# A change to a kernel

A Trainium2 kernel in Tile for eight cores. Each change is traced through the code before it is run; then its result is given, and at the end why.

## The inputs

From the reference program:

~~~python
kernel_name = 'mk_adj_preln_d2_adj_r2_b9e55c'
~~~

The reference program's inputs, by name, type and shape, before any split over the cores:

~~~text
x: bfloat16 [5120, 64]
adj: bfloat16 [5120, 5120]
L0_gnn_W_u: bfloat16 [64, 64]
L0_gnn_diag_u: bfloat16 [2048]
L0_gnn_par_u: bfloat16 [2]
L0_gnn_W_i: bfloat16 [64, 64]
L0_gnn_diag_i: bfloat16 [3072]
L0_gnn_par_i: bfloat16 [2]
L0_gnn_ln_gamma: bfloat16 [64]
L0_gnn_ln_beta: bfloat16 [64]
L1_gnn_W: bfloat16 [64, 128]
~~~

## The kernel

This version passes the check below.

~~~python
import concourse.bass as bass
from concourse import mybir
from concourse.masks import make_identity
BF = mybir.dt.bfloat16
F32 = mybir.dt.float32
ALU = mybir.AluOpType
ACTF = mybir.ActivationFunctionType
AX = mybir.AxisListType
GROUPS = [list(range(8))]
P = 128
NT = 40
EPS = 1e-5
LAT = {("PE", "PE"): 0.0, ("DVE", "DVE"): 0.13, ("ACT", "ACT"): 0.05}
class Plan:
    def __init__(self):
        self.ops = []
    def op(self, engs, deps, fn, prio=0.0, ready=0.0, banks=None, frees=None):
        o = dict(engs=engs, deps=[d for d in deps if d is not None], fn=fn, prio=prio, ready=ready,
                 banks=banks, frees=frees, i=len(self.ops))
        self.ops.append(o)
        return o
    def run(self, banks):
        free = {"PE": 0.0, "DVE": 0.0, "ACT": 0.0}
        pool = {b: 0.0 for b in banks}
        left = list(self.ops)
        while left:
            best = None
            for o in left:
                if any("end" not in d for d in o["deps"]):
                    continue
                if o["banks"] and not any(x in pool for x in o["banks"]):
                    continue
                mine = None
                for eng, dur in o["engs"]:
                    t = max([o["ready"]] + [d["end"] + LAT.get((d["eng"], eng), 0.18 if eng != "NET" else 0.0)
                                            for d in o["deps"]])
                    if o["banks"]:
                        t = max(t, min(pool[x] for x in o["banks"] if x in pool))
                    t = max(t, free.get(eng, 0.0))
                    if mine is None or t + dur < mine[3] + mine[4]:
                        mine = ((t, o["prio"], o["i"]), o, eng, t, dur)
                if best is None or mine[0] < best[0]:
                    best = mine
            _, o, eng, t, dur = best
            o["eng"], o["start"], o["end"] = eng, t, t + dur
            if eng in free:
                free[eng] = t + dur
            if o["banks"]:
                b = min((x for x in o["banks"] if x in pool), key=pool.get)
                del pool[b]
                o["bank"] = b
            if o["frees"]:
                pool[o["frees"]["bank"]] = t + dur + 0.18
            left.remove(o)
        for o in sorted(self.ops, key=lambda o: o["start"]):
            o["fn"](o)
def input_shard_spec():
    mesh = ("core_a", "core_b", "hbm")
    return {"adj": (None, mesh), "x": (mesh, None)}
def kernel(tc, ins, outs):
    nc = tc.nc
    adj, x, out = ins["adj"], ins["x"], outs[0]
    ET = mybir.EngineType
    with (
        tc.sbuf_pool(name="sb", bufs=1) as sb,
        tc.sbuf_pool(name="wk", bufs=3) as wk,
        tc.psum_pool(name="ps", bufs=1) as ps,
    ):
        def bank(i, shape, dt, name):
            return ps.tile(shape, dt, offset=i * 2048, name=name)
        pl = Plan()
        V, S, T_ = nc.vector, nc.scalar, nc.tensor
        dep = mybir.DependencyInfo(mybir.DependencyClass.Sync, mybir.DependencyReason.DATA)
        xo = sb.tile([P, 5, 64], BF, name="xo")
        nc.sync.dma_start(out=xo[:], in_=x.rearrange("(k p) f -> p k f", p=P))
        nat = sb.tile([P, 8, 5, 640], BF, name="nat")
        nv = nat[:].rearrange("p s b (k m) -> p (s b) k m", k=5)
        src = adj.rearrange("(s k p) n -> p s k n", s=8, p=P)
        def load(j, n=1):
            return nc.sync.dma_start(out=nat[:, j // 5, j % 5:j % 5 + n], in_=src[:, j // 5, j % 5:j % 5 + n])
        NE = 13
        par = sb.tile([P, 2], BF, name="par")
        nc.gpsimd.dma_start(out=par[0:64], in_=ins["L0_gnn_par_u"][:].partition_broadcast(64))
        nc.gpsimd.dma_start(out=par[64:128], in_=ins["L0_gnn_par_i"][:].partition_broadcast(64))
        S.preload_act_table(ACTF.Sqrt)
        idb = sb.tile([P, P], BF, name="idb")
        make_identity(nc, idb[:])
        wui = sb.tile([P, 64], BF, name="wui")
        dg = sb.tile([NT, P], BF, name="dg")
        load(0, 3)
        nc.sync.dma_start(out=wui[0:64], in_=ins["L0_gnn_W_u"][:, :])
        nc.sync.dma_start(out=wui[64:128], in_=ins["L0_gnn_W_i"][:, :])
        load(3, 2)
        nc.sync.dma_start(out=dg[0:16], in_=ins["L0_gnn_diag_u"].rearrange("(j p) -> j p", p=P))
        nc.sync.dma_start(out=dg[16:40], in_=ins["L0_gnn_diag_i"].rearrange("(j p) -> j p", p=P))
        load(5, 2)
        load(7)
        for j in range(8, NE):
            load(j)
        w1 = sb.tile([64, P], BF, name="w1")
        nc.gpsimd.dma_start(out=w1[:], in_=ins["L1_gnn_W"][:, :])
        gam = sb.tile([P, 64], BF, name="gam")
        nc.gpsimd.dma_start(out=gam[:], in_=ins["L0_gnn_ln_gamma"][:].partition_broadcast(P))
        bet = sb.tile([P, 64], BF, name="bet")
        nc.gpsimd.dma_start(out=bet[:], in_=ins["L0_gnn_ln_beta"][:].partition_broadcast(P))
        w1t = sb.tile([P, P], BF, name="w1t")
        nc.gpsimd.memset(w1t[:], 0.0)
        tb = sb.tile([P, 5, 65], BF, name="tb")
        nc.gpsimd.memset(tb[:, :, 64:65], 1.0)
        u = sb.tile([P, 5, P], BF, name="u")
        nc.gpsimd.memset(u[:], 0.0)
        epst = sb.tile([P, 1], F32, name="epst")
        V.memset(epst[:], EPS)
        adjT = sb.tile([P, NT, 5, P], BF, name="adjT")
        eall = sb.tile([P, 8, 5, 64], BF, name="eall")
        rcv1 = [sb.tile([P, 8, 65], BF, name=f"rcv1_{b}") for b in range(5)]
        rcv2 = [sb.tile([P, 8, 64], BF, name=f"rcv2_{b}") for b in range(5)]
        fin = [sb.tile([32, 8, 4, 64], BF, name=f"fin_{b}") for b in range(5)]
        bufs = [eall, *rcv1, *rcv2, *fin]
        with (
            tc.manual_schedule(engines={ET.PE, ET.DVE, ET.Activation, ET.SP}),
            tc.collective(replica_groups=GROUPS, shared_outs=[t[:] for t in bufs], sems=17) as cc,
        ):
            def send(dst, srct, sem, **kw):
                inc = cc.remote_dma_broadcast_einops(dst, srct, remote_sem=cc.sems[sem], **kw)
                cc.wait_inc(cc.sems[sem], inc, acquire=[dst])
            def dve(dur, deps, fn, **kw):
                return pl.op([("DVE", dur)], deps, lambda o: fn(), **kw)
            def act(dur, deps, fn, **kw):
                return pl.op([("ACT", dur)], deps, lambda o: fn(), **kw)
            def pe(dur, deps, fn, **kw):
                return pl.op([("PE", dur)], deps, lambda o: fn(), **kw)
            def net(dur, deps, fn, **kw):
                return pl.op([("NET", dur)], deps, lambda o: fn(), **kw)
            def bc(ap):
                return ap.unsqueeze(2).to_broadcast([P, 5, 64])
            zero = sb.tile([P, 512], BF, name="zero")
            V.memset(zero[:], 0.0)
            pid = V.partition_id()
            wu = bank(5, [P, 512], F32, "wu")
            for _ in range(9):
                T_.matmul(wu[:], lhsT=zero[:, 0:P], rhs=zero[:], start=True, stop=True)
            pp = sb.tile([P, 1], F32, name="pp")
            wf = sb.tile([P, 64], F32, name="wf")
            wsum = sb.tile([P, 2], F32, name="wsum")
            wc = sb.tile([P, 64], BF, name="wc")
            w_1 = act(0.35, [], lambda: S.activation(wf[:], wui[:], ACTF.Copy, accum_out=wsum[:, 0:1]), ready=4.1, prio=-8)
            w_2 = act(0.2, [w_1], lambda: S.mul(wsum[:, 1:2], wsum[:, 0:1], -1.0 / 64), prio=-8)
            w_3 = act(0.25, [w_2], lambda: S.activation(wf[:], wf[:], ACTF.Identity, bias=wsum[:, 1:2]), prio=-8)
            w_0 = dve(0.07, [], lambda: V.tensor_mul(pp[:], par[:, 0:1], par[:, 1:2]), ready=5.2, prio=-7)
            w_4 = act(0.25, [w_3, w_0], lambda: S.activation(wc[:], wf[:], ACTF.Copy, scale=pp[:]), prio=-8)
            setup = bank(0, [P, 1024], BF, "setup")
            mu = sb.tile([P, 5, 1], F32, name="mu")
            mo = sb.tile([P, 2, 5], F32, name="mo")
            mask = sb.tile([P, 2, NT], F32, name="mask")
            V.memset(mask[:], 0.0)
            V.memset(mask[:, 0, 0:16], 1.0)
            V.memset(mask[:, 1, 16:40], 1.0)
            V.tensor_copy(mo[:], mask[:, :, bass.ds(pid * 5, 5)])
            d_0 = None
            d_1 = pe(0.06, [], lambda: T_.transpose(setup[:, 0:NT], dg[:], idb[0:NT, 0:NT]), ready=5.3, prio=-9)
            d_2 = dve(0.1, [d_1], lambda: V.tensor_copy(mu[:], setup[:, bass.ds(pid * 5, 5)].unsqueeze(2)), prio=-9)
            bs = sb.tile([P, 5, 6], F32, name="bs")
            mv = sb.tile([P, 5, 2], F32, name="mv")
            sd = sb.tile([P, 5], F32, name="sd")
            r0 = sb.tile([P, 5], F32, name="r0")
            xm = sb.tile([P, 5, 64], F32, name="xm")
            rm = sb.tile([P, 2, 5], F32, name="rm")
            hd = sb.tile([P, 5, 2, 64], BF, name="hd")
            ego = sb.tile([P, 5, 64], F32, name="ego")
            em0 = sb.tile([P, 5], F32, name="em0")
            egoc = sb.tile([P, 5, 64], F32, name="egoc")
            def f_bs():
                for k in range(5):
                    V.bn_stats(bs[:, k, :], xo[:, k, :])
            def f_ba():
                for k in range(5):
                    V.bn_aggr(mv[:, k, :], bs[:, k, :])
            l_1 = dve(0.65, [], f_bs, ready=2.3, prio=-9)
            l_2 = dve(0.4, [l_1], f_ba, prio=-9)
            l_3 = act(0.2, [l_2], lambda: S.activation(sd[:], mv[:, :, 1], ACTF.Sqrt, bias=epst[:]), prio=-9)
            l_4 = dve(0.4, [l_2], lambda: V.tensor_sub(xm[:], xo[:], bc(mv[:, :, 0])), prio=-9)
            l_5 = dve(0.1, [l_3], lambda: V.reciprocal(r0[:], sd[:]), prio=-9)
            l_6 = dve(0.1, [l_5, d_0], lambda: V.tensor_mul(
                rm[:], mo[:], r0[:].unsqueeze(1).to_broadcast([P, 2, 5])), prio=-9)
            HK = ((0, 3), (3, 5))
            def f_hd(h, t):
                a, b = HK[h]
                V.scalar_tensor_tensor(hd[:, a:b, t, :], xm[:, a:b], 0.0,
                                       rm[:, t, a:b].unsqueeze(2).to_broadcast([P, b - a, 64]), ALU.max, ALU.mult)
            l_7 = [[dve(0.27 - 0.07 * h, [l_6, l_4], lambda h=h, t=t: f_hd(h, t), prio=-9) for t in range(2)]
                   for h in range(2)]
            l_8 = dve(0.4, [l_5, l_4, *l_7[1]], lambda: V.scalar_tensor_tensor(
                ego[:], xm[:], 0.0, bc(r0[:]), ALU.max, ALU.mult), prio=-5)
            l_9 = dve(0.4, [l_8], lambda: V.reduce_sum(em0[:], ego[:], AX.X), prio=-5)
            l_10 = dve(0.4, [l_9], lambda: V.scalar_tensor_tensor(
                egoc[:], bc(em0[:]), -1.0 / 64, ego[:], ALU.mult, ALU.add), prio=-5)
            eTs = sb.tile([P, 5, P], BF, name="eTs")
            et = sb.tile([P, 5, 64], F32, name="et")
            eo = [sb.tile([P, b - a, 64], BF, name=f"eo{a}") for a, b in HK]
            ep = {}
            def f_eT(h):
                a, b = HK[h]
                ep["T", h] = bank(7 - 6 * h, [P, b - a, P], BF, f"eT{h}")
                for k in range(a, b):
                    T_.transpose(ep["T", h][:, k - a, :], hd[:, k].rearrange("p t f -> p (t f)"), idb[:])
            def f_eTs(h):
                a, b = HK[h]
                (V.tensor_copy if h else S.copy)(eTs[:, a:b], ep["T", h][:])
            def f_em(h):
                a, b = HK[h]
                ep["e", h] = bank(h, [P, b - a, 64], F32, f"em{h}")
                for k in range(a, b):
                    T_.matmul(ep["e", h][:, k - a, :], lhsT=eTs[:, k, :], rhs=wc[:], start=(k == a), stop=True,
                              skip_group_check=True)
            def f_mu(h):
                a, b = HK[h]
                V.tensor_mul(et[:, a:b], ep["e", h][:], mu[:, a:b].to_broadcast([P, b - a, 64]))
            def f_eo(h):
                a, b = HK[h]
                ep["i", h] = V.tensor_add(eo[h][:], et[:, a:b], egoc[:, a:b])
            def f_eg(h):
                a, b = HK[h]
                send(eall[:, :, a:b, :], eo[h][:], 15 + h, repeat="R p k f -> S p R k f")
                if h:
                    for j in range(NE, NT):
                        ld = load(j)
                        if j == NE:
                            tc.add_manual_dep(ld.ins, ep["i", 1].ins.name, dep,
                                              reason="the gather takes the DMA engines first")
            e_5 = []
            for h in range(2):
                n = 3 - h
                e_1 = pe(0.06 * n, l_7[h], lambda h=h: f_eT(h), prio=-9)
                e_2 = (dve if h else act)(0.3, [e_1], lambda h=h: f_eTs(h), prio=-9)
                e_3 = pe(0.03 * n, [e_2, w_4, d_2], lambda h=h: f_em(h), prio=-9)
                e_4 = dve(0.07 + 0.07 * n, [e_3, d_2], lambda h=h: f_mu(h), prio=-9)
                e_4 = dve(0.07 + 0.07 * n, [e_4, l_10], lambda h=h: f_eo(h), prio=-9)
                e_5.append(net(1.9 + 0.5 * h, [e_4], lambda h=h: f_eg(h)))
            ta = bank(6, [P, 5, 64], F32, "ta")
            def arrive(j):
                return (4.4, 4.4, 4.4, 5.1, 5.1, 6.1, 6.1, 6.6)[j] if j < 8 else 6.6 + 0.497 * (j - 7) + (1.9 if j >= NE else 0.0)
            ptile = {}
            def f_t(o, j):
                pt = ptile[j] = bank(o["bank"], [P, 5, P], BF, f"pt{j}")
                for k in range(5):
                    T_.transpose(pt[:, k, :], nv[:, j, k, :], idb[:])
            def f_tc(o, j):
                if o["eng"] == "DVE":
                    V.tensor_copy(adjT[:, j], ptile[j][:])
                else:
                    S.copy(adjT[:, j], ptile[j][:])
            na = [0]
            def f_a(j):
                for k in range(5):
                    T_.matmul(ta[:, k, :], lhsT=nv[:, j, k, :], rhs=eall[:, j // 5, j % 5, :],
                              start=(na[0] == 0 and k == 0), stop=(na[0] == NT - 1), skip_group_check=True)
                na[0] += 1
            evac, a_ops = {}, []
            for j in range(NT):
                t_op = pl.op([("PE", 0.31)], [], lambda o, j=j: f_t(o, j), ready=arrive(j),
                             banks=(3, 5) if j % 5 == 4 else (2, 3, 4, 5), prio=103.5 if j % 5 == 4 else 50)
                evac[j] = pl.op([("DVE", 0.4), ("ACT", 0.58)], [t_op], lambda o, j=j: f_tc(o, j), prio=-3, frees=t_op)
                a_ops.append(pe(0.16, [e_5[1 if j % 5 > 2 else 0]], lambda j=j: f_a(j), ready=arrive(j), prio=20))
            base = sb.tile([P, 5, 64], F32, name="base")
            def f_base():
                nc.gpsimd.tensor_add(base[:], ego[:], xo[:])
                nc.gpsimd.tensor_add(base[:], base[:], bet[:].unsqueeze(1).to_broadcast([P, 5, 64]))
            def f_w1():
                eT = ep["w"] = bank(7, [P, 1, P], BF, "w1T")
                T_.transpose(eT[0:64, 0, 0:64], w1[:, 0:64], idb[0:64, 0:64])
                T_.transpose(eT[0:64, 0, 64:128], w1[:, 64:128], idb[0:64, 0:64])
            net(0.0, [l_8, e_5[1]], f_base)
            q_1 = pe(0.1, [e_5[1]], f_w1, prio=15)
            q_2 = act(0.2, [q_1], lambda: S.copy(w1t[0:64, :], ep["w"][0:64, 0, :]), prio=12)
            t_1 = [act(0.34, a_ops, lambda: S.copy(tb[:, :, 0:64], ta[:]), prio=-5)]
            x2 = sb.tile([P, 5, 64], F32, name="x2")
            y0 = sb.tile([P, 5, 64], F32, name="y0")
            deg = sb.tile([P, 5], F32, name="deg")
            rdeg = sb.tile([P, 5], F32, name="rdeg")
            g = sb.tile([P, 5, 64], BF, name="g")
            y = sb.tile([P, 5, 64], BF, name="y")
            hps, hss = {}, {}
            def f_b(b, s):
                half, q = divmod(s, 4)
                if q == 0:
                    hps[b, half] = bank((7, 6, 4)[(2 * b + half) % 3], [P, 4, 65], F32, f"hp{b}_{half}")
                for k in range(5):
                    T_.matmul(hps[b, half][:, q, :], lhsT=adjT[:, 5 * s + b, k, :], rhs=tb[:, k, :],
                              start=(q == 0 and k == 0), stop=(k == 4), skip_group_check=True)
            def f_hs(o, b, half):
                if half == 0:
                    hss[b] = sb.tile([P, 8, 65], BF, name=f"hs{b}")
                (V.tensor_copy if o["eng"] == "DVE" else S.copy)(hss[b][:, 4 * half:4 * half + 4, :], hps[b, half][:])
            def f_bsend(b):
                send(rcv1[b][:], hss[b][:], b, rearrange="R p S f -> S p R f")
            bn, b_units, b_evac = {}, [], {}
            for b in range(5):
                units = []
                for s in range(8):
                    d = [*t_1, evac[5 * s + b], *units[-1:]]
                    n = 2 * b + s // 4
                    if n >= 3:
                        d.append(b_evac[divmod(n - 3, 2)])
                    units.append(pe(0.165, d, lambda b=b, s=s: f_b(b, s), prio=100 + b))
                    if s % 4 == 3:
                        b_evac[b, s // 4] = pl.op([("DVE", 0.34)] if (b, s) == (4, 3) else [("ACT", 0.28)], units[-4:],
                                                  lambda o, b=b, half=s // 4: f_hs(o, b, half), prio=-4)
                bn[b] = net(1.25, [b_evac[b, 0], b_evac[b, 1]], lambda b=b: f_bsend(b))
                b_units += units
            cbs, sts, uss, zs, pair = {}, {}, {}, {}, {}
            def f_r(b):
                if b < 3:
                    pair[b] = bank(b, [P, 2, 256], F32, f"cb{b}")
                cb = cbs[b] = pair[b % 3][:, b // 3, :]
                sts[b] = sb.tile([P, 24], F32, name=f"st{b}")
                zs[b] = sb.tile([P, 64], F32, name=f"z{b}")
                uss[b] = sb.tile([P, P], BF, name=f"us{b}")
                for s in range(8):
                    T_.matmul(cb[:, 0:65], lhsT=idb[:], rhs=rcv1[b][:, s, :], start=(s == 0), stop=(s == 7))
            def f_sq(b):
                junk = wk.tile([P, 64], F32, name="junk")
                S.activation(junk[:], cbs[b][:, 0:64], ACTF.Square, accum_out=sts[b][:, 0:1])
            def f_sd(b):
                S.activation(sts[b][:, 1:2], sts[b][:, 0:1], ACTF.Sqrt, bias=epst[:], scale=1.0 / 64)
            def f_z(b):
                V.scalar_tensor_tensor(zs[b][:], cbs[b][:, 0:64], sts[b][:, 2:3], gam[:], ALU.mult, ALU.mult)
            def f_x2(b):
                V.tensor_add(x2[:, b], zs[b][:], base[:, b])
            def f_sd2(b):
                S.activation(sts[b][:, 12:13], sts[b][:, 11:12], ACTF.Sqrt, bias=epst[:])
            def f_u(b):
                V.tensor_scalar(u[:, b, 0:64], x2[:, b], sts[b][:, 10:11], 0.0, ALU.subtract, ALU.max)
            def f_uT(b):
                T_.transpose(cbs[b][:, 0:64].bitcast(BF), u[:, b], idb[:])
            def f_us(b):
                V.tensor_copy(uss[b][:], cbs[b][:, 0:64].bitcast(BF))
            def f_g(b):
                T_.matmul(cbs[b][:, 65:193], lhsT=uss[b][:], rhs=w1t[:], start=True, stop=True)
            def f_gs(b):
                V.tensor_scalar(g[:, b], cbs[b][:, 129:193], sts[b][:, 13:14], None, ALU.mult)
            def f_y0(b):
                V.scalar_tensor_tensor(y0[:, b], cbs[b][:, 65:129], sts[b][:, 13:14], x2[:, b], ALU.mult, ALU.add)
            def f_rd(b):
                S.activation(deg[:, b:b + 1], cbs[b][:, 64:65], ACTF.Copy, bias=1.0)
            gs, done = {}, {}
            for b in range(5):
                b_ = (0, 1, 2, 3, -1)[b]
                r = pe(0.27, [bn[b]], lambda b=b: f_r(b), prio=b_)
                a1 = act(0.2, [r], lambda b=b: f_sq(b), prio=b_)
                a2 = act(0.2, [a1], lambda b=b: f_sd(b), prio=b_)
                a3 = dve(0.07, [a2], lambda b=b: V.reciprocal(sts[b][:, 2:3], sts[b][:, 1:2]), prio=b_)
                a4 = dve(0.2, [a3], lambda b=b: f_z(b), prio=b_)
                a5 = dve(0.14, [a4], lambda b=b: f_x2(b), prio=b_)
                a6 = dve(0.13, [a5], lambda b=b: V.bn_stats(sts[b][:, 4:10], x2[:, b]), prio=b_)
                a7 = dve(0.07, [a6], lambda b=b: V.bn_aggr(sts[b][:, 10:12], sts[b][:, 4:10]), prio=b_)
                a8 = act(0.2, [a7], lambda b=b: f_sd2(b), prio=b_)
                a9 = dve(0.16, [a7], lambda b=b: f_u(b), prio=b_)
                a10 = pe(0.07, [a9], lambda b=b: f_uT(b), prio=b_)
                a11 = dve(0.13, [a10], lambda b=b: f_us(b), prio=b_)
                a12 = dve(0.07, [a8], lambda b=b: V.reciprocal(sts[b][:, 13:14], sts[b][:, 12:13]), prio=b_)
                a13 = pe(0.07, [a11, q_2], lambda b=b: f_g(b), prio=b_)
                gs[b] = dve(0.19, [a13, a12], lambda b=b: f_gs(b), prio=b_)
                a16 = act(0.2, [r], lambda b=b: f_rd(b), prio=40 + b)
                done[b] = [gs[b], a16]
            for b in range(5):
                done[b].append(dve(0.2, [gs[4]], lambda b=b: f_y0(b), prio=30 + b))
            rd = dve(0.1, [d[1] for d in done.values()], lambda: V.reciprocal(rdeg[:], deg[:]), prio=50)
            acc, nss = {}, {}
            def f_c(b, k, s):
                if b not in acc:
                    acc[b] = bank(3 + b, [P, 8, 64], F32, f"acc{b}")
                T_.matmul(acc[b][:, s, :], lhsT=adjT[:, 5 * s + b, k, :], rhs=g[:, k, :],
                          start=(s == 0 and k == 0), stop=(k == 4), skip_group_check=True)
            def f_ns(b):
                (V.tensor_copy if b % 2 else S.copy)(nss[b][:], acc[b][:])
            def f_csend(b):
                send(rcv2[b][:], nss[b][:], 5 + b, rearrange="R p S f -> S p R f")
            order = [(b, k) for k in range(3) for b in range(5)] + [(0, 3), (1, 3), (2, 3), (0, 4), (1, 4), (2, 4)]
            order += [(3, 3), (3, 4), (4, 3), (4, 4)]
            c_units = {b: [] for b in range(5)}
            for n, (b, k) in enumerate(order):
                prev = c_units[b][-8:]
                for s in range(8):
                    d = [gs[k], *([prev[s]] if k else [*b_units, *b_evac.values()])]
                    c_units[b].append(pe(0.033, d, lambda b=b, k=k, s=s: f_c(b, k, s), prio=200 + n))
            ov = out.rearrange("(r k q a) f -> k q r (a f)", r=8, k=5, a=4)
            for b in range(5):
                nss[b] = sb.tile([P, 8, 64], BF, name=f"ns{b}")
            nrs = {}
            def f_nr(b):
                nrs[b] = cbs[b][:, 0:64]
                for s in range(8):
                    T_.matmul(nrs[b], lhsT=idb[:], rhs=rcv2[b][:, s, :], start=(s == 0), stop=(s == 7))
            def f_y(b):
                V.scalar_tensor_tensor(y[:, b], nrs[b], rdeg[:, b:b + 1], y0[:, b], ALU.mult, ALU.add)
            def f_out(b):
                send(fin[b][:], y[:, b], 10 + b, repeat="R (q a) f -> S q R a f", sizes={"q": 32, "a": 4})
                nc.sync.dma_start(out=ov[b], in_=fin[b][:].rearrange("q r a f -> q r (a f)"))
            ys = {}
            for b in range(5):
                e1 = (dve if b % 2 else act)(0.55, c_units[b], lambda b=b: f_ns(b), prio=-3)
                n1 = net(1.25, [e1], lambda b=b: f_csend(b))
                n2 = pe(0.27, [n1, *done[b], rd],
                        lambda b=b: f_nr(b), prio=10 + b)
                ys[b] = [dve(0.2, [n2], lambda b=b: f_y(b), prio=-2)]
                net(1.25, ys[b], lambda b=b: f_out(b))
            pl.run([2, 3, 4, 5])
~~~

## The check

Each version is built for the chip and then run in the instruction-level simulator with its race detector on. The run must end, and the outputs must be finite and agree with the reference within bounds. A version can fail by a data race, a semaphore race, a deadlock, NaN or inf, wrong values, a read of memory that it has not written, or a refusal by the build. The simulator fills memory that was never written with NaN and refuses most reads of bytes that still belong to an earlier tile. Tile gives a tile its slot at its first write; tiles of one tag take their slots in the order in which the code first writes them, while other ready work may be reordered; a deadlock over slots is found when the kernel is built. The race detector takes semaphore waits and drains, with what follows from them, as order. Queue order serves between TensorE's matmuls and transposes, except in the row-tile case below; on another engine it does not order a compute instruction's write after an earlier compute instruction's read, whatever the distance. It also counts as data races, when nothing orders them, two engines on one PSUM bank and 32-partition quadrant, reads included; two matmuls from different row tiles of one tiling mode into one bank and quadrant; and two Pool instructions in which different Q7 cores both read or both write the same 16 partitions, the cores being counted from each operand's start partition. A wait on an engine's compute instruction covers its earlier compute instructions. Most reads of SBUF or PSUM bytes last written under another tensor's name are refused, padding included.

## Change 1, to the kernel above

~~~diff
--- before.py
+++ after.py
@@ -21,7 +21,7 @@
         return o
     def run(self, banks):
         free = {"PE": 0.0, "DVE": 0.0, "ACT": 0.0}
-        pool = {b: 0.0 for b in banks}
+        pool = dict(banks)
         left = list(self.ops)
         while left:
             best = None
@@ -78,21 +78,23 @@
         src = adj.rearrange("(s k p) n -> p s k n", s=8, p=P)
         def load(j, n=1):
             return nc.sync.dma_start(out=nat[:, j // 5, j % 5:j % 5 + n], in_=src[:, j // 5, j % 5:j % 5 + n])
-        NE = 13
+        NE = 10
+        dg = sb.tile([NT, P], BF, name="dg")
+        S.dma_start(out=dg[0:16], in_=ins["L0_gnn_diag_u"].rearrange("(j p) -> j p", p=P))
+        S.dma_start(out=dg[16:40], in_=ins["L0_gnn_diag_i"].rearrange("(j p) -> j p", p=P))
         par = sb.tile([P, 2], BF, name="par")
-        nc.gpsimd.dma_start(out=par[0:64], in_=ins["L0_gnn_par_u"][:].partition_broadcast(64))
-        nc.gpsimd.dma_start(out=par[64:128], in_=ins["L0_gnn_par_i"][:].partition_broadcast(64))
+        S.dma_start(out=par[0:64], in_=ins["L0_gnn_par_u"][:].partition_broadcast(64))
+        S.dma_start(out=par[64:128], in_=ins["L0_gnn_par_i"][:].partition_broadcast(64))
         S.preload_act_table(ACTF.Sqrt)
         idb = sb.tile([P, P], BF, name="idb")
         make_identity(nc, idb[:])
         wui = sb.tile([P, 64], BF, name="wui")
-        dg = sb.tile([NT, P], BF, name="dg")
+        cen = sb.tile([64, 64], BF, name="cen")
+        nc.gpsimd.tensor_scalar(cen[:], idb[0:64, 0:64], 1.0 / 64, None, ALU.subtract)
         load(0, 3)
         nc.sync.dma_start(out=wui[0:64], in_=ins["L0_gnn_W_u"][:, :])
         nc.sync.dma_start(out=wui[64:128], in_=ins["L0_gnn_W_i"][:, :])
         load(3, 2)
-        nc.sync.dma_start(out=dg[0:16], in_=ins["L0_gnn_diag_u"].rearrange("(j p) -> j p", p=P))
-        nc.sync.dma_start(out=dg[16:40], in_=ins["L0_gnn_diag_i"].rearrange("(j p) -> j p", p=P))
         load(5, 2)
         load(7)
         for j in range(8, NE):
@@ -138,7 +140,10 @@
             V.memset(zero[:], 0.0)
             pid = V.partition_id()
             wu = bank(5, [P, 512], F32, "wu")
-            for _ in range(9):
+            setup = bank(0, [P, 1024], BF, "setup")
+            for n in range(9):
+                if n == 6:
+                    T_.transpose(setup[:, 0:NT], dg[:], idb[0:NT, 0:NT])
                 T_.matmul(wu[:], lhsT=zero[:, 0:P], rhs=zero[:], start=True, stop=True)
             pp = sb.tile([P, 1], F32, name="pp")
             wf = sb.tile([P, 64], F32, name="wf")
@@ -147,78 +152,85 @@
             w_1 = act(0.35, [], lambda: S.activation(wf[:], wui[:], ACTF.Copy, accum_out=wsum[:, 0:1]), ready=4.1, prio=-8)
             w_2 = act(0.2, [w_1], lambda: S.mul(wsum[:, 1:2], wsum[:, 0:1], -1.0 / 64), prio=-8)
             w_3 = act(0.25, [w_2], lambda: S.activation(wf[:], wf[:], ACTF.Identity, bias=wsum[:, 1:2]), prio=-8)
-            w_0 = dve(0.07, [], lambda: V.tensor_mul(pp[:], par[:, 0:1], par[:, 1:2]), ready=5.2, prio=-7)
+            w_0 = dve(0.07, [], lambda: V.tensor_mul(pp[:], par[:, 0:1], par[:, 1:2]), ready=3.5, prio=-7)
             w_4 = act(0.25, [w_3, w_0], lambda: S.activation(wc[:], wf[:], ACTF.Copy, scale=pp[:]), prio=-8)
-            setup = bank(0, [P, 1024], BF, "setup")
-            mu = sb.tile([P, 5, 1], F32, name="mu")
-            mo = sb.tile([P, 2, 5], F32, name="mo")
             mask = sb.tile([P, 2, NT], F32, name="mask")
             V.memset(mask[:], 0.0)
             V.memset(mask[:, 0, 0:16], 1.0)
             V.memset(mask[:, 1, 16:40], 1.0)
-            V.tensor_copy(mo[:], mask[:, :, bass.ds(pid * 5, 5)])
-            d_0 = None
-            d_1 = pe(0.06, [], lambda: T_.transpose(setup[:, 0:NT], dg[:], idb[0:NT, 0:NT]), ready=5.3, prio=-9)
-            d_2 = dve(0.1, [d_1], lambda: V.tensor_copy(mu[:], setup[:, bass.ds(pid * 5, 5)].unsqueeze(2)), prio=-9)
+            mo = sb.tile([P, 3, 5], F32, name="mo")
+            V.memset(mo[:], 1.0)
+            V.tensor_copy(mo[:, 0:2, :], mask[:, :, bass.ds(pid * 5, 5)])
+            mud = sb.tile([P, 5], F32, name="mud")
+            d_1 = dve(0.07, [], lambda: V.tensor_copy(mud[:], setup[:, bass.ds(pid * 5, 5)]), ready=3.5, prio=-8)
+            d_2 = dve(0.07, [d_1], lambda: V.tensor_mul(
+                mo[:, 0:2, :], mo[:, 0:2, :], mud[:].unsqueeze(1).to_broadcast([P, 2, 5])), prio=-8)
+            HK = ((0, 3), (3, 5))
             bs = sb.tile([P, 5, 6], F32, name="bs")
-            mv = sb.tile([P, 5, 2], F32, name="mv")
-            sd = sb.tile([P, 5], F32, name="sd")
-            r0 = sb.tile([P, 5], F32, name="r0")
-            xm = sb.tile([P, 5, 64], F32, name="xm")
-            rm = sb.tile([P, 2, 5], F32, name="rm")
-            hd = sb.tile([P, 5, 2, 64], BF, name="hd")
+            mv = [sb.tile([P, b - a, 2], F32, name=f"mv{a}") for a, b in HK]
+            sd = [sb.tile([P, b - a], F32, name=f"sd{a}") for a, b in HK]
+            r0 = [sb.tile([P, b - a], F32, name=f"r0{a}") for a, b in HK]
+            xm = [sb.tile([P, b - a, 64], F32, name=f"xm{a}") for a, b in HK]
+            rm = [sb.tile([P, 3, b - a], F32, name=f"rm{a}") for a, b in HK]
+            hd = [sb.tile([P, b - a, 3, 64], BF, name=f"hd{a}") for a, b in HK]
             ego = sb.tile([P, 5, 64], F32, name="ego")
-            em0 = sb.tile([P, 5], F32, name="em0")
-            egoc = sb.tile([P, 5, 64], F32, name="egoc")
-            def f_bs():
-                for k in range(5):
+            def f_bs(h):
+                for k in range(*HK[h]):
                     V.bn_stats(bs[:, k, :], xo[:, k, :])
-            def f_ba():
-                for k in range(5):
-                    V.bn_aggr(mv[:, k, :], bs[:, k, :])
-            l_1 = dve(0.65, [], f_bs, ready=2.3, prio=-9)
-            l_2 = dve(0.4, [l_1], f_ba, prio=-9)
-            l_3 = act(0.2, [l_2], lambda: S.activation(sd[:], mv[:, :, 1], ACTF.Sqrt, bias=epst[:]), prio=-9)
-            l_4 = dve(0.4, [l_2], lambda: V.tensor_sub(xm[:], xo[:], bc(mv[:, :, 0])), prio=-9)
-            l_5 = dve(0.1, [l_3], lambda: V.reciprocal(r0[:], sd[:]), prio=-9)
-            l_6 = dve(0.1, [l_5, d_0], lambda: V.tensor_mul(
-                rm[:], mo[:], r0[:].unsqueeze(1).to_broadcast([P, 2, 5])), prio=-9)
-            HK = ((0, 3), (3, 5))
+            def f_ba(h):
+                for k in range(*HK[h]):
+                    V.bn_aggr(mv[h][:, k - HK[h][0], :], bs[:, k, :])
+            def f_xm(h):
+                a, b = HK[h]
+                V.tensor_sub(xm[h][:], xo[:, a:b], mv[h][:, :, 0:1].to_broadcast([P, b - a, 64]))
+            def f_rm(h):
+                a, b = HK[h]
+                V.tensor_mul(rm[h][:], mo[:, :, a:b], r0[h][:].unsqueeze(1).to_broadcast([P, 3, b - a]))
             def f_hd(h, t):
-                a, b = HK[h]
-                V.scalar_tensor_tensor(hd[:, a:b, t, :], xm[:, a:b], 0.0,
-                                       rm[:, t, a:b].unsqueeze(2).to_broadcast([P, b - a, 64]), ALU.max, ALU.mult)
-            l_7 = [[dve(0.27 - 0.07 * h, [l_6, l_4], lambda h=h, t=t: f_hd(h, t), prio=-9) for t in range(2)]
-                   for h in range(2)]
-            l_8 = dve(0.4, [l_5, l_4, *l_7[1]], lambda: V.scalar_tensor_tensor(
-                ego[:], xm[:], 0.0, bc(r0[:]), ALU.max, ALU.mult), prio=-5)
-            l_9 = dve(0.4, [l_8], lambda: V.reduce_sum(em0[:], ego[:], AX.X), prio=-5)
-            l_10 = dve(0.4, [l_9], lambda: V.scalar_tensor_tensor(
-                egoc[:], bc(em0[:]), -1.0 / 64, ego[:], ALU.mult, ALU.add), prio=-5)
-            eTs = sb.tile([P, 5, P], BF, name="eTs")
-            et = sb.tile([P, 5, 64], F32, name="et")
+                n = HK[h][1] - HK[h][0]
+                V.scalar_tensor_tensor(hd[h][:, :, t, :], xm[h][:], 0.0,
+                                       rm[h][:, t, :].unsqueeze(2).to_broadcast([P, n, 64]), ALU.max, ALU.mult)
+            def f_ego(h):
+                a, b = HK[h]
+                V.scalar_tensor_tensor(ego[:, a:b], xm[h][:], 0.0,
+                                       r0[h][:].unsqueeze(2).to_broadcast([P, b - a, 64]), ALU.max, ALU.mult)
+            l_2, l_7 = [], []
+            for h in range(2):
+                n = 3 - h
+                l_1 = dve(0.135 * n, [], lambda h=h: f_bs(h), ready=2.4, prio=-9)
+                l_2.append(dve(0.075 * n, [l_1], lambda h=h: f_ba(h), prio=-9))
+            for h in range(2):
+                n = 3 - h
+                p_ = -9 + 0.1 * h
+                l_3 = act(0.19, [l_2[h]], lambda h=h: S.activation(sd[h][:], mv[h][:, :, 1], ACTF.Sqrt, bias=epst[:]), prio=p_)
+                l_4 = dve(0.07 + 0.06 * n, [l_2[h]], lambda h=h: f_xm(h), prio=p_)
+                l_5 = dve(0.07, [l_3], lambda h=h: V.reciprocal(r0[h][:], sd[h][:]), prio=p_)
+                l_6 = dve(0.07, [l_5, d_2], lambda h=h: f_rm(h), prio=p_)
+                l_7.append([dve(0.07 + 0.066 * n, [l_6, l_4], lambda h=h, t=t: f_hd(h, t), prio=p_) for t in range(3)])
+            l_8 = [dve(0.07 + 0.066 * (3 - h), [l_7[1][2]], lambda h=h: f_ego(h), ready=7.0, prio=30) for h in range(2)]
+            eTs = sb.tile([P, 5, 2, P], BF, name="eTs")
             eo = [sb.tile([P, b - a, 64], BF, name=f"eo{a}") for a, b in HK]
             ep = {}
-            def f_eT(h):
-                a, b = HK[h]
-                ep["T", h] = bank(7 - 6 * h, [P, b - a, P], BF, f"eT{h}")
-                for k in range(a, b):
-                    T_.transpose(ep["T", h][:, k - a, :], hd[:, k].rearrange("p t f -> p (t f)"), idb[:])
-            def f_eTs(h):
-                a, b = HK[h]
-                (V.tensor_copy if h else S.copy)(eTs[:, a:b], ep["T", h][:])
+            def f_eT(h, t):
+                a, b = HK[h]
+                m = 64 if t else P
+                pt = ep["T", h, t] = bank(((7, 6), (1, 5))[h][t], [m, b - a, P], BF, f"eT{h}{t}")
+                for k in range(b - a):
+                    T_.transpose(pt[:, k, :], hd[h][:, k, 2, :] if t else hd[h][:, k, 0:2, :].rearrange("p t f -> p (t f)"),
+                                 idb[:])
+            def f_eTs(h, t):
+                a, b = HK[h]
+                (V.tensor_copy if t != h else S.copy)(eTs[0:64 if t else P, a:b, t, :], ep["T", h, t][:])
             def f_em(h):
                 a, b = HK[h]
                 ep["e", h] = bank(h, [P, b - a, 64], F32, f"em{h}")
                 for k in range(a, b):
-                    T_.matmul(ep["e", h][:, k - a, :], lhsT=eTs[:, k, :], rhs=wc[:], start=(k == a), stop=True,
+                    T_.matmul(ep["e", h][:, k - a, :], lhsT=eTs[:, k, 0, :], rhs=wc[:], start=(k == a), stop=False,
                               skip_group_check=True)
-            def f_mu(h):
-                a, b = HK[h]
-                V.tensor_mul(et[:, a:b], ep["e", h][:], mu[:, a:b].to_broadcast([P, b - a, 64]))
+                    T_.matmul(ep["e", h][:, k - a, :], lhsT=eTs[0:64, k, 1, :], rhs=cen[:], start=False, stop=True,
+                              skip_group_check=True)
             def f_eo(h):
-                a, b = HK[h]
-                ep["i", h] = V.tensor_add(eo[h][:], et[:, a:b], egoc[:, a:b])
+                ep["i", h] = (V.tensor_copy if h else S.copy)(eo[h][:], ep["e", h][:])
             def f_eg(h):
                 a, b = HK[h]
                 send(eall[:, :, a:b, :], eo[h][:], 15 + h, repeat="R p k f -> S p R k f")
@@ -231,15 +243,17 @@
             e_5 = []
             for h in range(2):
                 n = 3 - h
-                e_1 = pe(0.06 * n, l_7[h], lambda h=h: f_eT(h), prio=-9)
-                e_2 = (dve if h else act)(0.3, [e_1], lambda h=h: f_eTs(h), prio=-9)
-                e_3 = pe(0.03 * n, [e_2, w_4, d_2], lambda h=h: f_em(h), prio=-9)
-                e_4 = dve(0.07 + 0.07 * n, [e_3, d_2], lambda h=h: f_mu(h), prio=-9)
-                e_4 = dve(0.07 + 0.07 * n, [e_4, l_10], lambda h=h: f_eo(h), prio=-9)
-                e_5.append(net(1.9 + 0.5 * h, [e_4], lambda h=h: f_eg(h)))
+                p_ = -9 + 0.1 * h
+                e_2 = []
+                for t in range(2):
+                    e_1 = pe(0.06 * n, [*l_7[h][:2], l_7[h][2 if t else 1]], lambda h=h, t=t: f_eT(h, t), prio=p_)
+                    e_2.append((dve if t != h else act)(0.3, [e_1], lambda h=h, t=t: f_eTs(h, t), prio=p_))
+                e_3 = pe(0.07 * n, [*e_2, w_4], lambda h=h: f_em(h), prio=p_)
+                e_4 = (dve if h else act)(0.28, [e_3], lambda h=h: f_eo(h), prio=p_)
+                e_5.append(net(2.0 + 0.5 * h, [e_4], lambda h=h: f_eg(h)))
             ta = bank(6, [P, 5, 64], F32, "ta")
             def arrive(j):
-                return (4.4, 4.4, 4.4, 5.1, 5.1, 6.1, 6.1, 6.6)[j] if j < 8 else 6.6 + 0.497 * (j - 7) + (1.9 if j >= NE else 0.0)
+                return (4.4, 4.4, 4.4, 5.0, 5.0, 6.0, 6.0, 6.5)[j] if j < 8 else 6.6 + 0.497 * (j - 7) + (1.9 if j >= NE else 0.0)
             ptile = {}
             def f_t(o, j):
                 pt = ptile[j] = bank(o["bank"], [P, 5, P], BF, f"pt{j}")
@@ -260,7 +274,7 @@
             for j in range(NT):
                 t_op = pl.op([("PE", 0.31)], [], lambda o, j=j: f_t(o, j), ready=arrive(j),
                              banks=(3, 5) if j % 5 == 4 else (2, 3, 4, 5), prio=103.5 if j % 5 == 4 else 50)
-                evac[j] = pl.op([("DVE", 0.4), ("ACT", 0.58)], [t_op], lambda o, j=j: f_tc(o, j), prio=-3, frees=t_op)
+                evac[j] = pl.op([("DVE", 0.4), ("ACT", 0.58)], [t_op], lambda o, j=j: f_tc(o, j), prio=-3, frees=t_op, ready=6.0)
                 a_ops.append(pe(0.16, [e_5[1 if j % 5 > 2 else 0]], lambda j=j: f_a(j), ready=arrive(j), prio=20))
             base = sb.tile([P, 5, 64], F32, name="base")
             def f_base():
@@ -270,7 +284,7 @@
                 eT = ep["w"] = bank(7, [P, 1, P], BF, "w1T")
                 T_.transpose(eT[0:64, 0, 0:64], w1[:, 0:64], idb[0:64, 0:64])
                 T_.transpose(eT[0:64, 0, 64:128], w1[:, 64:128], idb[0:64, 0:64])
-            net(0.0, [l_8, e_5[1]], f_base)
+            net(0.0, [*l_8, e_5[1]], f_base)
             q_1 = pe(0.1, [e_5[1]], f_w1, prio=15)
             q_2 = act(0.2, [q_1], lambda: S.copy(w1t[0:64, :], ep["w"][0:64, 0, :]), prio=12)
             t_1 = [act(0.34, a_ops, lambda: S.copy(tb[:, :, 0:64], ta[:]), prio=-5)]
@@ -405,4 +419,4 @@
                         lambda b=b: f_nr(b), prio=10 + b)
                 ys[b] = [dve(0.2, [n2], lambda b=b: f_y(b), prio=-2)]
                 net(1.25, ys[b], lambda b=b: f_out(b))
-            pl.run([2, 3, 4, 5])
+            pl.run({2: 0.0, 3: 0.0, 4: 0.0, 5: 6.5})
~~~

### Trace

1. Hunks in order.
 - `run` takes a dict, so bank 5 opens at 6.5.
 - `NE` goes 13 to 10. The `dg` and `par` loads move to the ACT queue. `cen` [64,64] is new, on Pool.
 - The `setup` transpose (bank 0) moves into the warm-up loop.
 - `mo` grows to [P,3,5] and takes `mud` as a factor. `mv/sd/r0/xm/rm/hd` split per half, and `hd` gets a third slot. `et`, `egoc`, `em0` and `mu` go.
 - `eTs` becomes [P,5,2,P]. `eT` uses banks 7, 6 (half 0) and 1, 5 (half 1). `em` accumulates two matmuls per k in bank h.
 - `f_eo` is a copy from PSUM. `arrive` changes slightly, evacuations get `ready=6.0`, and `l_8` is now a list.

2. Is the algebra kept? Before: eo = mu·(hd·wc) + ego − mean(ego). Now `mo[:, 0:2]` is mask times `mud`, so slots 0 and 1 of `hd` carry mu, and slot 2 has factor 1.0·r0, which is ego. The second matmul multiplies by `cen` = idb − 1/64, which is centering. 63/64 and −1/64 are exact in bf16. `mu` is applied once, through `mo`. Rounding ego to bf16 before the product is small beside the bf16 output `eo`. The algebra holds.

3. PSUM accumulation in `f_em`, half 0. k=0 has `start=True`, clearing bank 0's bits and writing columns 0–63; the `cen` matmul then adds there. k=1 has `start=False`: its columns 64–127 have clear bits, so it overwrites, then the `cen` matmul adds. k=2 does the same. Half 1 opens at k=3 with `start=(k == a)` in bank 1. This is the Trainium skill's PSUM rule of one first_mm per bank and quadrant with disjoint columns. The K=64 operands `eTs[0:64, k, 1, :]` and `cen` both start at partition 0, and there is no second row tile of that mode.

4. Who writes the new bytes? `eTs[0:64, a:b, 1]` and `eTs[:, a:b, 0]` are written by `f_eTs`, both in `e_2`, on which `e_3` depends. `hd` slot 2 is `l_7[h][2]`, which `e_1` for t=1 lists. `mo` row 2 comes from `V.memset(mo[:], 1.0)`. `mud` reads `setup[:, ds(pid*5,5)]`, inside the 40 written columns. `cen` follows `make_identity` and stays on partitions 0–63 for input and output. Every new operand has a writer earlier in the emission.

5. Engine choice: `(dve if t != h else act)` in the plan matches `V.tensor_copy if t != h else S.copy`, and `e_4` matches `f_eo` as well. ScalarE and VectorE read PSUM and write SBUF bf16, which is legal. Pool touches only SBUF.

6. Bank 5 is the real question: `eT11` sits there outside the planner's allocation, and only the constant 6.5 keeps `pt` away. Emission sorts by start time, so the plan has to be computed.
 DVE: `l_1` 2.4–2.805 and –3.075; `l_2` 3.075–3.30 and –3.45; `l_4[0]` –3.70; `l_4[1]` –3.89; `l_5[0]` –3.96; `d_1` –4.03; `w_0` –4.10; `l_5[1]` –4.17; `d_2` –4.24; `l_6` 4.37–4.44 and –4.51; `l_7[0]` from 4.57, ends 4.838, 5.106, 5.374; `l_7[1]` ends 5.576, 5.778, 5.98.
 ACT: `l_3` 3.48–3.67 and –3.86; `w_1` 4.1 through `w_4`, ending 5.30.
 PE: j0, j1, j2 in banks 2, 3, 4 at 4.4, 4.71, 5.02, ending 5.33. `e_1(0,0)` 5.33–5.51, `e_1(0,1)` 5.554–5.734, `e_1(1,0)` 5.958–6.078, `e_1(1,1)` 6.16–6.28.

7. Continue to the reader of bank 5. `e_2(0,0)` ACT 5.69–5.99; `e_2(0,1)` DVE 5.98–6.28. evac0 at 6.0: ACT ends 6.58, DVE would end 6.68, so ACT. `e_2(1,0)` DVE 6.28–6.58. `e_2(1,1)`, the ACT read of bank 5, has its data at 6.46 but ACT is free at 6.58: it starts at 6.58. `e_3(0)` takes PE 6.46–6.67. Transpose j3 is ready at 5.0, bank 5 opens at 6.5, PE is free at 6.67, so j3 takes bank 5 at 6.67. The read at 6.58 is emitted before the write at 6.67, by 0.09. Tile then sees `eT11` fully used before `pt3` is first written, and puts the wait in. The margin is thin but the plan is plain arithmetic, identical in every build.

8. The other direction in bank 5: `wu` is last written by warm-up matmuls issued before the plan runs, with no reader, and PE to PE order covers `eT11`'s write. Closed by the warm-up loop's position.

9. Remaining reused banks. Bank 0: `d_1` reads `setup` at 3.96, while `em0` is written at 6.46. Bank 1: `eT10` is read at 6.28–6.58, and `e_3(1)` needs both `e_2`, so it starts after 6.88+0.18. Bank 6: `eT01` is read by 6.28, and `ta` is first written only behind `e_5`. Bank 7: `w1T` comes behind `e_5[1]`. All are in emission order.

10. `NE = 10`: could `f_t(10)` be emitted before `load(10)`? arrive(10) = 6.6+0.497·3+1.9 = 9.99. After 6.67: j3 to 6.98, j5 to 7.29, `e_3(1)` 7.29–7.43, `l_8[0]` DVE 7.38–7.648, `e_4(1)` 7.648–7.928. `f_eg(1)` starts at 7.928 and issues loads 10..39, about 2 before 9.99. The manual dependency names `ep["i", 1]`, set by `f_eo(1)` earlier. Tiles 8 and 9 are loaded up front.

11. Late banks: does a `pt` remain in bank 4 when `hp1_0` takes it? The last arrival is 6.6+0.497·32+1.9 = 24.4. PE work after about 9.3 sums to roughly 16, so transposes of priority 50 end near 25.5, ahead of the priority-100 units. `hp1_0` follows eight units of 0.165, which leaves time for the evacuation. The j%5 = 4 tiles use only banks 3 and 5. No overlap appears, though this one is estimated, not stepped through.

12. `ego` is now written at 7.38 and later. `f_base` waits on `*l_8` and `e_5[1]`, so it is emitted after both halves are written. The semaphore indices 15 and 16 and the sends are unchanged. SBUF grows by under 2 KiB in `hd` and `eTs`, while `et` and `egoc` leave.

13. Forecast: no fault was found. The riskiest new access is the ACT read of `eT11` in bank 5, ordered before `pt3` by `5: 6.5` together with the PE slot of `e_3(0)`. A slip in that arithmetic could show as a slot deadlock. The change is expected to pass.

Verdict before the run: it passes the check (chance of passing: 83 in 100).

### Result

The version passed the check.

## Why change 1 passed

A near version deadlocked:

~~~text
concourse.bass_interp.DeadlockException: Deadlock detected!
Tile eT11_292 (needed by I-293, InstMatmult from kernel.py::219) is waiting for a slot of tag 'offset=10240 bytes=2048 bufs=1 align_bytes=32' of pool 'ps' (bufs=1); all of that tag's slots are held by pt3_274.
If the tiles on a line above must be live at the same time, raise bufs= for their tag or give some of them another tag.
If tiles on the same bytes must be live at the same time, give one of them other bytes, for example with offset= or a larger ring window.
Core 0, ins I-294, InstMatmult from kernel.py::219 deadlocked waiting for instruction I-293, InstMatmult from kernel.py::219 to start in instruction I-294
[cut]
~~~

From that version to this one:

~~~diff
--- before.py
+++ after.py
@@ -22,5 +22,5 @@
     def run(self, banks):
         free = {"PE": 0.0, "DVE": 0.0, "ACT": 0.0}
-        pool = {b: 0.0 for b in banks}
+        pool = dict(banks)
         left = list(self.ops)
         while left:
@@ -153,5 +153,5 @@
             w_2 = act(0.2, [w_1], lambda: S.mul(wsum[:, 1:2], wsum[:, 0:1], -1.0 / 64), prio=-8)
             w_3 = act(0.25, [w_2], lambda: S.activation(wf[:], wf[:], ACTF.Identity, bias=wsum[:, 1:2]), prio=-8)
-            w_0 = act(0.1, [], lambda: S.activation(pp[:], par[:, 0:1], ACTF.Copy, scale=par[:, 1:2]), ready=3.6, prio=-8)
+            w_0 = dve(0.07, [], lambda: V.tensor_mul(pp[:], par[:, 0:1], par[:, 1:2]), ready=3.5, prio=-7)
             w_4 = act(0.25, [w_3, w_0], lambda: S.activation(wc[:], wf[:], ACTF.Copy, scale=pp[:]), prio=-8)
             mask = sb.tile([P, 2, NT], F32, name="mask")
@@ -420,3 +420,3 @@
                 ys[b] = [dve(0.2, [n2], lambda b=b: f_y(b), prio=-2)]
                 net(1.25, ys[b], lambda b=b: f_out(b))
-            pl.run([2, 3, 4, 5])
+            pl.run({2: 0.0, 3: 0.0, 4: 0.0, 5: 6.5})
~~~

The weakest place is bank 5, which `((7, 6), (1, 5))[h][t]` gives to `eT11` although the planner also hands that bank to the `pt` tiles. The deciding rule, from the code and the message, is that the slot's next tile waits for the earlier one's release.

In the near version bank 5 is free from 0.0. Recounted with its ACT `w_0`, tile j3 takes it at 5.51, before `eT11` is written at 6.15. The copy freeing `pt3` is planned for ACT at 6.88, behind the ACT copy of `eT11` at 6.58. `eT11` thus waits for `pt3`, whose release waits behind a reader of `eT11`. The message names that pair and `offset=10240`, which is 5 × 2048. The ACT queue leg is recounted from the plan, not printed.

With `5: 6.5` in `pl.run` and `pool = dict(banks)`, the order reverses: `eT11` is written at 6.16 and its ACT read planned at 6.58. `e_3(0)` holds PE to 6.67, so `pt3` comes after. Moving `w_0` to DVE delays `l_5[1]` by 0.06 and the DVE steps from `d_2` through `l_7` by only 0.01. The pool change alone was not run, but with the new `w_0` and bank 5 open at 0.0, j3 would still start at 5.51.

On a chip. No chip run of this version is shown, and a pass in the simulator leaves that open.

The trace in hindsight. Steps 6 and 7 decided it: they replayed the planner and found the read of `eT11` at 6.58 ahead of the `pt3` write at 6.67. Recounted, every printed start and end in them agrees, as do 7.928 in step 10 and 24.4 in step 11. Step 11 rests on an estimate, "sums to roughly 16", and was not stepped through; the pass settles its doubt about late banks for the simulator only. Step 13 left open a slot deadlock; the near version's run shows the deadlock.

To carry over. When a hand-placed PSUM tile shares a bank with tiles that a planner places, replay the planner's start times, and check that the first tile's last reader is emitted before the next tile's first write.
